# A change to a kernel

A Trainium2 kernel in raw Bass. Each change is traced through the code before it is run; then its result is given, and at the end why.

## The inputs

From the reference program:

~~~python
kernel_name = 'mk_gnn_resnorm_d1_gnn_r8_e929a3'
~~~

The reference program's inputs, by name, type and shape:

~~~text
x: float32 [12500, 64]
src: int32 [412500]
dst: int32 [412500]
edge_attr_18: float32 [412500, 18]
L0_gnn_qkv_w: float32 [64, 128]
L0_gnn_qkv_b: float32 [128]
L0_gnn_k_rpe_w: float32 [18, 32]
L0_gnn_k_rpe_b: float32 [32]
L0_gnn_q_rpe_w: float32 [18, 32]
L0_gnn_q_rpe_b: float32 [32]
L0_gnn_v_rpe_w: float32 [18, 64]
L0_gnn_v_rpe_b: float32 [64]
~~~

## The kernel

This version passes the check below. Parts that the changes do not touch are left out, as marked.

~~~python
import itertools
import math
from contextlib import ExitStack
import numpy as np
import concourse.bass as bass
from concourse import mybir
F32 = mybir.dt.float32
BF16 = mybir.dt.bfloat16
I16 = mybir.dt.int16
I32 = mybir.dt.int32
ALU = mybir.AluOpType
ACT = mybir.ActivationFunctionType
AX = mybir.AxisListType
P = 128
N, E = 12500, 412500
DIM, H, D = 64, 4, 8
DH, VD = H * D, DIM // H
ATTR = 18
NB = math.ceil(N / P)
NN = NB * P
CT = 4
CE = CT * P
NU = 8
NS = 4
NCH = math.ceil(E / (CE * NU)) * NU
EP = NCH * CE
NT = NCH * CT
KV = DH + DIM
REC = KV + H
K0, V0 = H, H + DH
ROW = 104
WP = 101
WG = NCH // WP
# ... lines 34 to 36 left out
BIG = 2.0 ** 100
SUM = 4
RB = 4
QB = 8
# ... lines 41 to 72 stand in the diff
               q_rpe_w, q_rpe_b, v_rpe_w, v_rpe_b, out):
    id_dram = nc.dram_tensor("id_dram", (NCH, 3, CE), I16, kind="Internal").ap()
    kv_dram = nc.dram_tensor("kv_dram", (NN, KV), F32, kind="Internal").ap()
    rec_dram = nc.dram_tensor("rec_dram", (RROWS, ROW), F32, kind="Internal").ap()
    qx_dram = nc.dram_tensor("qx_dram", (NN, QX), F32, kind="Internal").ap()
    with ExitStack() as keep:
        def kept(name, shape, dt=F32):
            return keep.enter_context(nc.sbuf_tensor(name, shape, dt))
        T = dict(
            iota_row=kept("iota_row", [P, P], BF16),
            iota_f=kept("iota_f", [P, P]),
            iota_p=kept("iota_p", [P, 1]),
            ident=kept("ident", [P, P]),
            later=kept("later", [P, P]),
# ... lines 87 to 92 stand in the diff
            crowded=kept("crowded", [1, 1], I32),
            outside=kept("outside", [P, 1]),
            more=kept("more", [1, NB], I32),
            win_row=kept("win_row", [1, NCH], I32),
            flag=kept("flag", [1, 1], I32),
        )
        T["qx"] = kept("qx", [P, NB, QX])
        T["qx_ring"] = [T["qx"][:, k, :] for k in range(QB)]
        first = max(SLOTS[t] for t in RANK_OF[::RB])
        T["rec_0"] = T["qx"][:, QB:NB, :].rearrange("p b f -> p (b f)")[:, 0:first * ROW].rearrange("p (s f) -> p s f", f=ROW)
        T["qx_in"] = [keep.enter_context(nc.semaphore(f"qx_in{k}")) for k in range(QB)]
        T["rec_in_0"] = keep.enter_context(nc.semaphore("rec_in0"))
        digits = keep.enter_context(ExitStack())
        T["lo_f"] = digits.enter_context(nc.sbuf_tensor("lo_f", [P, NT], F32))
        T["hi_f"] = digits.enter_context(nc.sbuf_tensor("hi_f", [P, NT], F32))
        T["src_f"] = digits.enter_context(nc.sbuf_tensor("src_f", [P, NT], F32))
# ... lines 109 to 113 left out
def tables_stage(nc, T, xT, src_lin, src_tiles, dst_lin, dst_tiles, qkv_w, qkv_b, k_rpe_w, k_rpe_b,
                 q_rpe_w, q_rpe_b, v_rpe_w, v_rpe_b, id_dram, kv_dram, rec_dram):
    iota_row, iota_f, iota_p, ident, later = (T[k] for k in ("iota_row", "iota_f", "iota_p", "ident", "later"))
    lo_f, hi_f, src_f, qx, room = (T[k] for k in ("lo_f", "hi_f", "src_f", "qx", "room"))
    base, deg, w_attr, win_row, outside = (T[k] for k in ("base", "deg", "w_attr", "win_row", "outside"))
    GT, NG = 64, 4
    GROUPS = -(-NT // GT)
    ROW_TILES = WG * CT
    COLS = ROW_TILES * NEAR
# ... lines 123 to 126 left out
    with ExitStack() as ctx:
        def sb(name, shape, dt=F32):
            return ctx.enter_context(nc.sbuf_tensor(name, shape, dt))
        def sem(name):
            return ctx.enter_context(nc.semaphore(name))
# ... lines 132 to 159 left out
        incl = sb("incl", [P, NB])
# ... lines 161 to 166 left out
        tail = sb("tail", [P, ROW])
        ps_count = ctx.enter_context(nc.psum_tensor("ps_count", [P, 512], F32))
        ps_hist = ctx.enter_context(nc.psum_tensor("ps_hist", [P, 512], F32))
        ps_row = ctx.enter_context(nc.psum_tensor("ps_row", [P, 512], F32))
        ps_x = [ctx.enter_context(nc.psum_tensor(f"ps_x{i}", [P, 8, P], F32)) for i in range(2)]
# ... lines 172 to 175 left out
        w_zero, consts, pool_consts, room_set = (sem(n) for n in ("w_zero", "consts", "pool_consts", "room_set"))
        steps, near_made, near_done = sem("steps"), sem("near_made"), sem("near_done")
# ... lines 178 to 190 left out
        def _(sp):
# ... lines 192 to 223 left out
            for g in range(NXG):
# ... lines 225 to 234 left out
                if g == 9:
                    sp.wait_ge(ids_made, WG + 2)
# ... lines 237 to 243 left out
        def _(pool):
            pool.iota(iota_i[:, :], pattern=[[1, P]], base=0, channel_multiplier=0).then_inc(pool_consts, 1)
            pool.iota(iota_pi[:, :], pattern=[[0, 1]], base=0, channel_multiplier=1).then_inc(pool_consts, 1)
# ... lines 247 to 250 left out
            pool.memset(ident[:, :], 0.0).then_inc(pool_consts, 1)
            pool.memset(later[:, :], 1.0).then_inc(pool_consts, 1)
            pool.wait_ge(pool_consts, 6)
            pool.affine_select(out=ident[:, :], in_=ident[:, :], compare_op=ALU.not_equal, fill=1.0,
                               base=0, pattern=[[-1, P]], channel_multiplier=1).then_inc(pool_consts, 1)
# ... lines 256 to 261 stand in the diff
            pool.wait_ge(org_in, 16)
            pool.tensor_single_scalar(win_row[:, :], origin[0:1, :].rearrange("p (u j) -> p u j", j=CT)[:, :, 0],
                                      float(NN - WIN), ALU.min).then_inc(wins_made, 1)
            pool.wait_ge(src_in, 16)
            pool.tensor_copy(src_f[:, :], src_i[:, :]).then_inc(src_wide, 1)
# ... lines 267 to 273 stand in the diff
            def step(ins):
                nonlocal n
                n += 1
                ins.then_inc(steps, 1)
                dve.wait_ge(steps, n)
            def window_check():
                by_unit = lambda rows: rows[:, :].rearrange("p (g j) -> p g j", j=CT)
                per_unit = minus_win[:, :].unsqueeze(2).broadcast_to((WP, WG, CT))
# ... lines 282 to 308 left out
            for g in range(GROUPS):
                tiles = min(GT, NT - GT * g)
# ... lines 311 to 369 left out
        def _(pe):
            done = 0
            def node_tiles(n):
                nonlocal done
                for b in range(done, min(done + n, NB)):
# ... lines 375 to 379 left out
                    last = nc.tensor.matmul(ps_x[i][:, b % XG, :], xt[i][:, b % XG * P:(b % XG + 1) * P], w_qkv[:, :],
# ... lines 381 to 388 left out
            for q in range(WP):
# ... lines 390 to 392 left out
                last = nc.tensor.matmul(ps_count[0:WP, 0:COLS], pick_row[:, P - 1 - q:P - 1 - q + WP],
# ... lines 394 to 398 left out
            for g in range(LGROUPS):
                pe.wait_ge(hot_made, g + 1)
                for k in range(LG):
                    c = LG * g + k
                    last = nc.tensor.matmul(ps_hist[:, 0:NB], lo_hots[g % 2][:, k // 2, :, k % 2], hi_counts[g % 2][:, k // 2, :, k % 2],
# ... lines 404 to 412 left out
        def _(act):
            def tables(g):
# ... lines 415 to 419 left out
                act.activation(qx[:, XG * g:XG * (g + 1), 0:DH], ps_x[i][:, 0:XG, 0:DH], ACT.Copy,
                               scale=float(D) ** -0.5).then_inc(x_read, 1)
# ... lines 422 to 440 left out
            for g in range(8, NXG):
                tables(g)
            act.wait_ge(narrowed, 2)
# ... lines 444 to 450 stand in the diff
            return ctx.enter_context(nc.sbuf_tensor(name, shape, dt))
        def sem(name):
            return ctx.enter_context(nc.semaphore(name))
        dst_i = sb("dst_i", [P, NT], I32)
        ids_b = [sb(f"ids_b{c}", [P, 3, CE], I16) for c in range(NU)]
        edge_in = [sb(f"edge_in{c}", [P, CE]) for c in range(NU)]
        w_in = [sb(f"w_in{c}", [P, FEAT]) for c in range(NU)]
        kvg = [sb(f"kvg{c}", [P, CT, KV]) for c in range(NS)]
        dst_x = [sb(f"dst_x{c}", [P, CT], I32) for c in range(NU)]
        lo_hotT = [sb(f"lo_hotT{c}", [P, CE]) for c in range(NS)]
        lo_hot = [sb(f"lo_hot{c}", [P, CT, P], BF16) for c in range(NU)]
# ... lines 462 to 476 stand in the diff
        most = sb("most", [NB, 1])
        more_i = sb("more_i", [NB, 1], I32)
        minus_p = sb("minus_p", [P, 1])
        ident_b = sb("ident_b", [P, P], BF16)
        ones_b = sb("ones_b", [P, P], BF16)
        number_b = sb("number_b", [P, P], BF16)
        later_b = sb("later_b", [P, P], BF16)
        one = sb("one", [P, 1])
        rank = [sb(f"rank{c}", [P, CT]) for c in range(NU)]
        first = [sb(f"first{c}", [P, CT]) for c in range(NU)]
        place_i = [sb(f"place_i{c}", [P, CT], I32) for c in range(NU)]
        recs = [sb(f"recs{c}", [P, CT, REC + DH]) for c in range(NU)]
        qk = [sb(f"qk{i}", [P, CT, DH]) for i in range(NS)]
        def pb(name, shape):
# ... lines 491 to 496 stand in the diff
        biases = sem("biases")
        const_in, consts_up = sem("const_in"), sem("consts_up")
        deg_up, more_steps, more_made, more_out, last_in = (sem(n) for n in ("deg_up", "more_steps", "more_made", "more_out", "last_in"))
        loaded = [sem(f"loaded{c}") for c in range(NU)]
        lo_hotT_made, dst_hotT_made, hots_made, ranked = sem("lo_hotT_made"), sem("dst_hotT_made"), sem("hots_made"), sem("ranked")
# ... lines 502 to 505 left out
        counted, table_ready, looked, placed = sem("counted"), sem("table_ready"), sem("looked"), sem("placed")
        scattered = [sem(f"scattered{c}") for c in range(NU)]
        room_steps = sem("room_steps")
# ... lines 509 to 514 stand in the diff
        LOADED = {False: 0, True: 16 * 3 * (NCH // NU)}
        PARTS = 7
# ... lines 517 to 527 stand in the diff
                step(u, u % NU, u // NU)
        def starts(u, n):
            return isinstance(u, int) and u < n
        def ends(u, n):
            return isinstance(u, int) and u >= NCH - n
        def slot(j, turn, back):
            return (j - back) % NU, turn + (j - back) // NU
        def x_part_in(sp, k):
            b0, b1 = PART * k, PART * (k + 1)
            sp.dma_start(qx[:, b0:b1, DH:DH + DIM], x[P * b0:P * b1, :].rearrange("(b p) f -> p b f", p=P)).then_inc(x_rows, 16)
        def rows_part_out(sp, k):
            b0, b1 = PART * k, PART * (k + 1)
            sp.dma_start(qx_dram[P * b0:P * b1, :].rearrange("(b p) f -> p b f", p=P), qx[:, b0:b1, :]).then_inc(qx_out, 16)
        def load_loop(sp, general):
            z = UNITS[general]
            if general:
                sp.dma_start(dst_i[:, :], dst_tiles).then_inc(dst_in, 16)
            def step(u, j, turn):
                if starts(u, NU) and not general:
                    sp.wait_ge(slots_set[j], 2)
                else:
                    sp.wait_ge(ranked, z + u - NU + 1)
                    sp.wait_ge(feats, z + u - NU + 1)
                at_u = bass.ds(u, 1)
                sp.dma_start(edge_in[j][WIN:WIN + ATTR, :].rearrange("a (j e) -> a j e", j=CT),
                             attr[at_u, :, :].rearrange("u (j a) e -> a (u j) e", j=CT)).then_inc(loaded[j], 16)
                sp.dma_start(ids_b[j][:, :, :], id_dram[at_u, :, :].partition_broadcast(P).rearrange("p a k e -> p (a k) e")).then_inc(loaded[j], 16)
                if not general:
                    w = sp.value_load(win_row[0:1, at_u], min_val=0, max_val=NN - WIN)
                    sp.dma_start(w_in[j][0:WIN, 0:KV], kv_dram[bass.ds(w, WIN), :]).then_inc(loaded[j], 16)
                    if starts(u, NU + PARTS) and u >= NU:
                        x_part_in(sp, u - NU)
                    if ends(u, PARTS):
                        if u == NCH - PARTS:
                            sp.wait_ge(x_rows, 16 * PARTS)
                            sp.wait_ge(based, 1)
                        rows_part_out(sp, u - (NCH - PARTS))
            steps(sp, step)
        def send_loop(pool, general):
# ... lines 567 to 582 left out
            def step(u, j, turn):
                if general:
                    if not starts(u, NS):
                        pool.wait_ge(feats, z + u - NS + 1)
                    gather(u, j, turn)
                if not starts(u, LAG):
                    send(u - LAG, slot(j, turn, LAG)[0])
# ... lines 590 to 593 left out
        def vector_loop(dve, general):
            z = UNITS[general]
            def at_dst(u, j):
                if general:
                    dve.tensor_copy(dst_x[j][:, :], dst_i[:, bass.ds(u * CT, CT)]).then_inc(dst_hotT_made, 1)
            def hots(u, j):
                tiles = bass.ds(u * CT, CT)
                dve.tensor_tensor(lo_hot[j][:, :, :], lo_f[:, tiles].unsqueeze(2).broadcast_to((P, CT, P)),
                                  ps_const[:, 0:1, :].broadcast_to((P, CT, P)), ALU.is_equal)
# ... lines 603 to 615 stand in the diff
            def pick(u, j, m):
                if m == 0:
                    dve.wait_ge(looked, z + u + 1)
                ins = dve.tensor_tensor_reduce(
                    out=picked[j % NS][:, m, :], in0=hi_hot[j][:, m, :], in1=ps_look[j % NS][:, m, 0:NB], scale=1.0, scalar=0.0,
                    op0=ALU.mult, op1=ALU.add, accum_out=first[j][:, m:m + 1])
                if m == CT - 1:
                    ins.then_inc(placed, 1)
            def place(u, j):
                dve.wait_ge(kv_copied, z + u + 1)
                dve.wait_ge(placed, z + u + 1)
                dve.wait_ge(ranked, z + u + 1)
                dve.scalar_tensor_tensor(place_i[j][:, :], first[j][:, :], float(EP + P), rank[j][:, :], ALU.min, ALU.add).then_inc(filled, 1)
                dve.tensor_tensor(qk[j % NS][:, :, :], recs[j][:, :, REC:REC + DH], recs[j][:, :, K0:V0], ALU.mult).then_inc(dotted, 1)
            def total(u, j):
                dve.wait_ge(dotted, z + u + 1)
                dve.tensor_reduce(recs[j][:, :, 0:H], qk[j % NS][:, :, :].rearrange("p j (h d) -> p j h d", h=H),
                                  AX.X, ALU.add).then_inc(totalled, 1)
            def picks(u, j):
                for m in range(CT):
                    pick(u, j, m)
# ... lines 637 to 655 stand in the diff
                prepare(1, 1)
                at = lambda u: u % NU
                for u in range(HEAD - 4):
                    picks(u, at(u))
                    place(u, at(u))
                    total(u, at(u))
                    ranks(u + 1, at(u + 1), (u + 1) // NU)
# ... lines 663 to 667 left out
                for v in (u + 2, u + 3):
                    ranks(v, at(v), v // NU)
                    prepare(v, at(v))
                total(u, at(u))
                picks(u + 1, at(u + 1))
                for v in (u + 4, u + 5):
                    ranks(v, at(v), v // NU)
                    prepare(v, at(v))
                place(u + 1, at(u + 1))
# ... lines 677 to 688 stand in the diff
                    last = nc.tensor.matmul(ps_cnt[:, 0:NB], lo_hot[j][:, m, :], hi_hot[j][:, m, :], start=False, stop=False,
                                            skip_group_check=True)
                last.then_inc(counted, 1)
                pe.wait_ge(lo_hotT_made, z + u + 1)
                if not starts(u, NS):
                    pe.wait_ge(placed, z + u - NS + 1)
                elif u == 1:
                    pe.wait_ge(more_steps, 4 if general else 1)
                for m in range(CT):
                    last = nc.tensor.matmul(ps_look[j % NS][:, m, 0:NB], lo_hotT[j % NS][:, P * m:P * (m + 1)], free_rec[j % 2][:, :],
                                            start=True, stop=True)
                last.then_inc(looked, 1)
                pe.wait_ge(loaded[j], LOADED[general] + LOADS[general] * turn + LOADS[general])
                if general:
                    pe.wait_ge(kv_got[j], 16 * CT * turn + 16 * CT)
                else:
                    pe.wait_ge(dst_hotT_made, u + 1)
                if not starts(u, 2):
                    pe.wait_ge(kv_copied, z + u - 1)
                for m in range(CT):
                    tile = slice(P * m, P * (m + 1))
                    if general:
                        nc.tensor.matmul(ps_feat[j % 2][:, m, :], edge_in[j][WIN:K_ROWS, tile], w_in[j][WIN:K_ROWS, :],
                                         start=True, stop=False)
                        last = nc.tensor.matmul(ps_feat[j % 2][:, m, 0:KV], ident[:, :], kvg[j % NS][:, m, :], start=False, stop=True)
                    else:
# ... lines 715 to 721 stand in the diff
                act.wait_ge(feats, z + u + 1)
                if general or not starts(u, NU):
                    act.wait_ge(scattered[j], (16 * sent[j] if general else 0) + 16 * CT * turn)
                act.activation(recs[j][:, :, K0:REC + DH], ps_feat[j % 2][:, :, :], ACT.Copy).then_inc(kv_copied, 1)
            def offsets(u, j, turn):
                act.wait_ge(loaded[j], LOADED[general] + LOADS[general] * turn + LOADS[general])
                if not starts(u, NS):
                    act.wait_ge(looked, z + u - NS + 1)
                act.activation(lo_hotT[j % NS][:, :], ids_b[j][:, 0, :], ACT.Abs, bias=minus_p[:, 0:1]).then_inc(lo_off, 1)
                if not general:
                    act.activation(edge_in[j][0:WIN, :], ids_b[j][0:WIN, 2, :], ACT.Abs, bias=minus_p[0:WIN, 0:1]).then_inc(dst_off, 1)
            def turned(u, j):
                act.wait_ge(lo_off, z + u + 1)
                act.activation(lo_hotT[j % NS][:, :], lo_hotT[j % NS][:, :], ACT.Relu, scale=-1.0, bias=one[:, 0:1]).then_inc(lo_hotT_made, 1)
# ... lines 736 to 739 left out
            def step(u, j, turn):
                ahead, ahead_turn = slot(j, turn, -2)
                soon = starts(u, 3)
                if not ends(u, 2) and not soon:
                    offsets(u + 2, ahead, ahead_turn)
                act.wait_ge(counted, z + u + 1)
                act.activation(free_rec[(j + 1) % 2][:, :], ps_cnt[:, 0:NB], ACT.Copy).then_inc(table_ready, 1)
                if soon:
                    records(u, j, turn)
                    offsets(u + 2, ahead, ahead_turn)
                if not ends(u, 2):
                    turned(u + 2, ahead)
                if not starts(u, 4):
                    before, before_turn = slot(j, turn, 1)
                    records(u - 1, before, before_turn)
            for u in range(2):
                offsets(u, u, 0)
# ... lines 757 to 788 stand in the diff
                nonlocal n
                n += 1
                ins.then_inc(room_steps, 1)
                dve.wait_ge(room_steps, n)
            step(dve.tensor_tensor(beyond[:, :], ranked_deg[:, :], room[:, :], ALU.is_gt))
            step(dve.reduce_max(any_beyond[:, :], beyond[:, :], AX.X))
            dve.sem_inc(beyond_made, 1)
# ... lines 796 to 798 left out
        def in_doubt(eng, again):
            eng.wait_ge(wrong_made, 2)
# ... lines 801 to 803 left out
        def passes_by_tile(dve, turn):
            dve.wait_ge(deg_up, turn + 1)
            dve.reduce_max(most[:, :], ps_look[1][0:NB, 0, :], AX.X).then_inc(more_steps, 1)
            dve.wait_ge(more_steps, 3 * turn + 1)
# ... lines 808 to 820 left out
        def compare(dve):
            n = 0
            def step(ins):
                nonlocal n
                n += 1
                ins.then_inc(wrong_steps, 1)
                dve.wait_ge(wrong_steps, n)
# ... lines 828 to 835 left out
            dve.sem_inc(wrong_made, 1)
# ... lines 837 to 839 left out
        def again_vector(dve):
            n = 8
            def step(ins):
                nonlocal n
                n += 1
                ins.then_inc(wrong_steps, 1)
                dve.wait_ge(wrong_steps, n)
            step(dve.tensor_copy(deg[:, :], true_deg[:, :]))
            step(dve.memset(beyond[:, :], 1.0))
            step(dve.tensor_tensor_scan(incl[:, :], beyond[:, :], deg[:, :], 0.0, ALU.mult, ALU.add))
            step(dve.tensor_tensor(column[:, :], incl[:, :], deg[:, :], ALU.subtract))
            dve.sem_inc(true_sums, 1)
            dve.wait_ge(true_rows, 1)
            step(dve.tensor_copy(real[:, :], ps_look[0][:, 0, 0:1]))
            dve.tensor_scalar(base[:, :], column[:, :], real[:, 0:1], None, ALU.add).then_inc(true_based, 1)
# ... lines 855 to 867 stand in the diff
            act.activation(free_rec[0][:, :], base[:, :], ACT.Copy).then_inc(table_ready, 1)
            act.wait_ge(qx_out, 16 * PARTS)
            act.activation(qx[:, :, QX - 1:QX].bitcast(I32).rearrange("p b a -> p (b a)"), base[:, :], ACT.Copy).then_inc(based, 1)
# ... lines 871 to 879 left out
        def again_pool(pool):
# ... lines 881 to 883 left out
            for j in range(NU):
                pool.wait_ge(scattered[j], 16 * sent[j] + 16 * CT * (NCH // NU))
# ... lines 886 to 895 left out
        def _(pool):
# ... lines 897 to 912 left out
            pool.wait_ge(T["qx_in"][0], 16)
            pool.indirect_dma_start(T["rec_0"][:, 0:SLOTS[RANK_OF[0]], :].rearrange("p s f -> p (s f)"), None, rec_dram[:, :],
                                    bass.IndirectOffsetOnAxis(T["qx_ring"][0][:, QX - 1:QX].bitcast(I32), 0)).then_inc(T["rec_in_0"], 16)
        @block.vector
        def _(dve):
            dve.memset(edge_in[0][WIN:WIN + 32, :], 1.0).then_inc(slots_set[0], 1)
            dve.tensor_copy(w_in[0][:, :], w_attr[:, :]).then_inc(slots_set[0], 1)
            dve.tensor_scalar(minus_p[:, :], iota_p[:, :], -1.0, None, ALU.mult).then_inc(biases, 1)
            dve.memset(one[:, :], 1.0).then_inc(biases, 1)
            dve.tensor_copy(ident_b[:, :], ident[:, :]).then_inc(const_in, 1)
            dve.memset(ones_b[:, :], 1.0).then_inc(const_in, 1)
            dve.tensor_copy(number_b[:, :], iota_p[:, :].broadcast_to((P, P))).then_inc(const_in, 1)
            dve.tensor_copy(later_b[:, :], later[:, :]).then_inc(const_in, 1)
            dve.wait_ge(consts_up, 1)
            passes_by_tile(dve, 0)
            vector_loop(dve, False)
            compare(dve)
            in_doubt(dve, again_vector)
# ... lines 931 to 937 stand in the diff
                last = nc.tensor.transpose(ps_const[:, k, :], turned[:, :], ident_b[:, :])
            last.then_inc(consts_up, 1)
            tensor_loop(pe, False)
            pe.wait_ge(wrong_made, 1)
            nc.tensor.matmul(ps_look[0][0:1, 0, 0:1], any_wrong[:, 0:1], one_col[:, 0:1], start=True,
                             stop=True).then_inc(wrong_summed, 1)
            in_doubt(pe, again_tensor)
            pe.wait_ge(beyond_made, 1)
            nc.tensor.matmul(ps_look[0][0:1, 0, 0:1], any_beyond[:, 0:1], one_col[:, 0:1], start=True,
                             stop=True).then_inc(beyond_summed, 1)
        @block.scalar
        def _(act):
            act.activation(free_rec[0][:, :], base[:, :], ACT.Copy).then_inc(table_ready, 1)
            act.activation(qx[:, :, QX - 1:QX].bitcast(I32).rearrange("p b a -> p (b a)"), base[:, :], ACT.Copy).then_inc(based, 1)
# ... lines 952 to 954 left out
def attend_stage(nc, T, rec_dram, qx_dram, out):
    iota_row, iota_p, iota_f, ident, base, deg, more = (T[k] for k in ("iota_row", "iota_p", "iota_f", "ident", "base", "deg", "more"))
    ranked_deg, node_i, crowded = (T[k] for k in ("ranked", "node_i", "crowded"))
    with ExitStack() as ctx:
        def sb(name, shape, dt=F32):
            return ctx.enter_context(nc.sbuf_tensor(name, shape, dt))
        def sem(name):
            return ctx.enter_context(nc.semaphore(name))
        def pb(name, shape):
            return ctx.enter_context(nc.psum_tensor(name, shape, F32))
# ... lines 965 to 970 left out
        qx, rec_0, rec_in_0, qx_in = T["qx_ring"], T["rec_0"], T["rec_in_0"], T["qx_in"]
# ... lines 972 to 1052 left out
        def overflow(eng, loop, after=None, before=None):
# ... lines 1054 to 1076 left out
        def _(pool):
# ... lines 1078 to 1108 left out
            def send(b):
                rows = rows_of(b)
# ... lines 1111 to 1133 left out
        def _(pe):
# ... lines 1135 to 1148 left out
            for b in range(NB):
# ... lines 1150 to 1156 left out
                for k in range(0, s, SUM):
                    n = min(SUM, s - k)
                    last = nc.tensor.matmul(ps_sum[i][:, 0:n, :], ident[:, :], msg[i][:, k:k + n, :], start=(k == 0),
# ... lines 1160 to 1162 left out
        def _(dve):
            def chained(sem_of, kept):
                def step(ins):
                    kept[0] += 1
                    ins.then_inc(sem_of, 1)
                    dve.wait_ge(sem_of, kept[1] + kept[0])
# ... lines 1169 to 1250 left out
            def scale(b):
# ... lines 1252 to 1315 left out
        def _(act):
            def exps(p, logits, negated, totals):
                for h in range(H):
                    last = act.activation(p[:, h, :], logits[:, h, :], ACT.Exp, bias=negated[:, h:h + 1],
                                          accum_out=totals[:, h:h + 1])
# ... lines 1321 to 1349 left out
            def statistics(b):
# ... lines 1351 to 1354 left out
                act.activation(spread_out[:, 1, :], row, ACT.Square, bias=minus_mean[:, b:b + 1],
                               accum_out=spread[:, b:b + 1]).then_inc(squared, 1)
# ... lines 1357 to 1424 left out
~~~

## The check

Each version is built for the chip and then run in the instruction-level simulator with its race detector on. The run must end, and the outputs must be finite and agree with the reference within bounds. A version can fail by a data race, a semaphore race, a deadlock, NaN or inf, wrong values, a read of memory that it has not written, or a refusal by the build. The simulator fills memory that was never written with NaN and refuses most reads of bytes that still belong to an earlier tile.

## Change 1, to the kernel above

~~~diff
--- before.py
+++ after.py
@@ -41,32 +41,34 @@
 YB = 42
 SX = 128
 XG = 7
-def slots_by_rank(rows, per_row, mean, risk):
+def slots_by_rank(nodes, per_tile, tiles, mean, risk):
     tail, term, s = [1.0], math.exp(-mean), 0
     while tail[-1] > 1e-15:
         tail.append(max(tail[-1] - term, 0.0))
         s += 1
         term *= mean / s
+    def more_than(k, q):
+        ways = lambda i: math.lgamma(nodes + 1) - math.lgamma(i + 1) - math.lgamma(nodes - i + 1)
+        return sum(math.exp(ways(i) + i * math.log(q) + (nodes - i) * math.log1p(-q)) for i in range(k + 1, min(nodes, k + 3000) + 1))
     slots = []
-    for t in range(per_row):
-        n = 0
-        while True:
-            q = tail[n + 1] if n + 1 < len(tail) else 0.0
-            if rows * sum(math.comb(per_row, k) * q ** k * (1 - q) ** (per_row - k) for k in range(t + 1, per_row + 1)) < risk:
-                break
+    for t in range(tiles):
+        k, n = per_tile * t, 0
+        while n + 1 < len(tail) and tail[n + 1] > 0.0 and (nodes * tail[n + 1] > k + 1 or more_than(k, tail[n + 1]) >= risk):
             n += 1
         slots.append(max(n, 12))
     return slots
-SLOTS = slots_by_rank(P, NB, E / N, 1e-3)
+SLOTS = slots_by_rank(N, P, NB, E / N, 1e-3)
 SMAX, SMIN = max(SLOTS), min(SLOTS)
 RROWS = EP + P + CE
 REAL_TILES = -(-E // P)
 QX = DH + DIM + 1
 NEAR = 7
-KEYS = -(-NB // 8) * 8
+COLS_4 = -(-NB // 4) * 4
+LEAST = P - 2
+ID = 2 ** 14
 AHEAD = RB + 2
 RANK_OF = [NB - 1, NB - 2, NB - 3, *range(NB - 3)]
-assert SMAX + SX + P <= CE and WP * WG == NCH and NCH % NU == 0 and NB % (2 * XG) == 0 and NT % 32 == 0
+assert NN <= ID and SMAX < LEAST and SMAX + SX + P <= CE and WP * WG == NCH and NCH % NU == 0 and NB % (2 * XG) == 0 and NT % 32 == 0
 def row_of(v):
     return v.rearrange("(a n) -> a n", a=1)
 def gnn_kernel(nc, x, xT, src_lin, src_tiles, dst_lin, dst_tiles, attr, qkv_w, qkv_b, k_rpe_w, k_rpe_b,
@@ -87,6 +89,7 @@
             base=kept("base", [P, NB]),
             deg=kept("deg", [P, NB]),
             w_attr=kept("w_attr", [P, FEAT]),
+            nothing=kept("nothing", [P, P], BF16),
             room=kept("room", [P, NB]),
             ranked=kept("ranked_deg", [P, NB]),
             node_i=kept("node_i", [P, NB], I32),
@@ -256,6 +259,7 @@
             pool.affine_select(out=later[:, :], in_=later[:, :], compare_op=ALU.is_gt, fill=0.0,
                                base=0, pattern=[[1, P]], channel_multiplier=-1).then_inc(pool_consts, 1)
             pool.memset(tail[:, :], 0.0).then_inc(tail_zero, 1)
+            pool.memset(T["nothing"][:, :], 0.0).then_inc(room_set, 1)
             changes = [t for t in range(NB) if t == 0 or SLOTS[t] != SLOTS[t - 1]]
             for t0, t1 in zip(changes, changes[1:] + [NB]):
                 pool.memset(room[:, t0:t1], float(SLOTS[t0] + 1)).then_inc(room_set, 1)
@@ -267,7 +271,7 @@
             pool.wait_ge(src_wide, 1)
             pool.wait_ge(wins_made, 1)
             pool.wait_ge(pool_consts, 8)
-            pool.wait_ge(room_set, len(changes))
+            pool.wait_ge(room_set, len(changes) + 1)
         @block.vector
         def _(dve):
             n = 0
@@ -444,7 +448,7 @@
 def sort_stage(nc, T, x, attr, dst_tiles, id_dram, kv_dram, rec_dram, qx_dram):
     iota_p, ident, later = (T[k] for k in ("iota_p", "ident", "later"))
     lo_f, hi_f, src_f, base, w_attr, win_row, flag = (T[k] for k in ("lo_f", "hi_f", "src_f", "base", "w_attr", "win_row", "flag"))
-    deg, more, iota_f, qx = (T[k] for k in ("deg", "more", "iota_f", "qx"))
+    deg, more, iota_f, iota_row, qx = (T[k] for k in ("deg", "more", "iota_f", "iota_row", "qx"))
     room, ranked_deg, node_i, crowded, outside = (T[k] for k in ("room", "ranked", "node_i", "crowded", "outside"))
     with ExitStack() as ctx:
         def sb(name, shape, dt=F32):
@@ -462,15 +466,24 @@
         hi_hot = [sb(f"hi_hot{c}", [P, CT, NB], BF16) for c in range(NU)]
         free_rec = [sb(f"free_rec{i}", [P, NB]) for i in range(2)]
         picked = [sb(f"picked{c}", [P, CT, NB]) for c in range(NS)]
-        matches = [sb(f"matches{c}", [P, CT * (CT + 1) // 2 * P], BF16) for c in range(NS)]
+        matches = [sb(f"matches{c}", [P, CT * (CT + 1) // 2 * P], BF16) for c in range(2)]
         more_dram = nc.dram_tensor("more_dram", (NB,), I32, kind="Internal").ap()
-        by_deg = [dst_i[:, 128 * k:128 * k + KEYS] for k in range(7)]
-        keys = [v[:, 0:NB].bitcast(F32) for v in by_deg[0:2]]
-        in_order = by_deg[2].bitcast(F32)
-        column, beyond = (v[:, 0:NB].bitcast(F32) for v in by_deg[3:5])
-        order_i, high_i = (v[:, 0:NB] for v in by_deg[5:7])
+        PER_TURN = 4
+        PASS_TURNS = COLS_4 // PER_TURN
+        beyond = dst_i[:, 0:NB].bitcast(F32)
+        column = dst_i[:, 128:128 + NB].bitcast(F32)
+        packed, nth_col, tile_col = (sb(n, [P, COLS_4]) for n in ("packed", "nth_col", "tile_col"))
+        before_key, spot = (sb(n, [P, COLS_4 + 1]) for n in ("before_key", "spot"))
+        keys = before_key[:, 1:COLS_4 + 1]
+        four_spots = sb("four_spots", [P, PER_TURN])
+        spot_i, digit_i = (sb(n, [P, COLS_4], I32) for n in ("spot_i", "digit_i"))
+        key_hot = [sb(f"key_hot{i}", [P, P], BF16) for i in range(2)]
+        nth_hot = [sb(f"nth_hot{i}", [P, P]) for i in range(2)]
+        tile_hot = [sb(f"tile_hot{i}", [P, NB]) for i in range(2)]
+        by_key, key_junk = nth_hot
+        rest_b = sb("rest_b", [P, P], BF16)
         real = sb("real", [P, 1])
-        true_deg, incl = (dst_i[:, 128 * k:128 * k + NB].bitcast(F32) for k in (7, 8))
+        true_deg, incl = (dst_i[:, 128 * k:128 * k + NB].bitcast(F32) for k in (2, 3))
         any_wrong = sb("any_wrong", [P, 1])
         any_beyond = sb("any_beyond", [P, 1])
         one_col = sb("one_col", [P, 1])
@@ -491,6 +504,8 @@
             return ctx.enter_context(nc.psum_tensor(name, shape, F32))
         ps_const = ctx.enter_context(nc.psum_tensor("ps_const", [P, 8, P], BF16))
         ps_cnt = pb("ps_cnt", [P, 512])
+        ps_key = ps_cnt[:, P:2 * P]
+        ps_order = ps_cnt[:, 2 * P:2 * P + NB]
         ps_feat = [pb(f"ps_feat{i}", [P, CT, FEAT]) for i in range(2)]
         ps_look = [pb(f"ps_look{c}", [P, CT, P]) for c in range(NS)]
         slots_set, dst_in = [sem(f"slot_set{c}") for c in range(NU)], sem("sort_dst_in")
@@ -509,6 +524,8 @@
         order_steps, beyond_made, beyond_summed, based, x_rows, qx_out = (
             sem(n) for n in ("order_steps", "beyond_made", "beyond_summed", "based", "x_rows", "qx_out"))
         units_sent = sem("units_sent")
+        key_hots, key_sums, found, spots_kept, spot_hots, spot_sums = (
+            sem(n) for n in ("key_hots", "key_sums", "found", "spots_kept", "spot_hots", "spot_sums"))
         wrong_steps, wrong_made, wrong_summed = sem("wrong_steps"), sem("wrong_made"), sem("wrong_summed")
         true_sums, true_rows, true_based = sem("true_sums"), sem("true_rows"), sem("true_based")
         LOADS = {False: 16 * 3, True: 16 * 2}
@@ -517,11 +534,33 @@
         PART = NB // PARTS
         sent = [sum(u * CT + m < REAL_TILES for u in range(c, NCH, NU) for m in range(CT)) for c in range(NU)]
         UNITS = {False: 0, True: NCH}
+        RANKED = 10 + 3 + 5 + 4
         HEAD = 2 * NU
+        BOTH = 2 * COLS_4 + 2
+        ONCE = COLS_4 + 2
         def steps(eng, step, head=True):
             for u in range(HEAD if head else 0):
                 step(u, u % NU, u // NU)
             with eng.Fori(HEAD // NU, NCH // NU - 1) as it:
+                for j in range(NU):
+                    step(NU * it + j, j, it)
+            for u in range(NCH - NU, NCH):
+                step(u, u % NU, u // NU)
+        def steps_with_order(eng, step, one_column, after_pass, at, keep=None):
+            first = HEAD // NU
+            for k in range(3):
+                with eng.Fori(first, first + PASS_TURNS) as it:
+                    for j in range(NU):
+                        of_turn, q = PER_TURN * it - PER_TURN * first, j // 2
+                        column_of_order = None
+                        if j % 2 == at:
+                            column_of_order = lambda: one_column[k](of_turn + q, q % 2, q)
+                        elif keep and k == 1 and j == NU - 1:
+                            column_of_order = lambda: keep(of_turn)
+                        step(NU * it + j, j, it, column_of_order)
+                after_pass[k]()
+                first += PASS_TURNS
+            with eng.Fori(first, NCH // NU - 1) as it:
                 for j in range(NU):
                     step(NU * it + j, j, it)
             for u in range(NCH - NU, NCH):
@@ -603,13 +642,13 @@
                 dve.tensor_tensor(hi_hot[j][:, :, :], hi_f[:, tiles].unsqueeze(2).broadcast_to((P, CT, NB)),
                                   ps_const[:, 0:1, 0:NB].broadcast_to((P, CT, NB)), ALU.is_equal).then_inc(hots_made, 1)
             def ranks(u, j, turn):
-                if general or not starts(u, NS):
-                    dve.wait_ge(ranked, z + u - NS + 1)
+                if general or not starts(u, 2):
+                    dve.wait_ge(ranked, z + u - 1)
                 dve.wait_ge(loaded[j], LOADED[general] + LOADS[general] * turn + LOADS[general])
                 for m in range(CT):
                     before, junk = P * (m + 1), P * (m * (m + 1) // 2)
                     last = dve.scalar_tensor_tensor(
-                        matches[j % NS][:, junk:junk + before], ids_b[j][:, 1, 0:before], src_f[:, bass.ds(u * CT + m, 1)],
+                        matches[j % 2][:, junk:junk + before], ids_b[j][:, 1, 0:before], src_f[:, bass.ds(u * CT + m, 1)],
                         ps_const[:, CT - m:CT + 1, :].rearrange("p a e -> p (a e)"),
                         ALU.is_equal, ALU.mult, accum_out=rank[j][:, m:m + 1])
                 last.then_inc(ranked, 1)
@@ -637,19 +676,74 @@
             def prepare(u, j):
                 at_dst(u, j)
                 hots(u, j)
-            def step(u, j, turn):
+            def step(u, j, turn, column_of_order=None):
                 at = lambda back: slot(j, turn, back)[0]
                 if not ends(u, -2):
                     picks(u - 2, at(2))
                 total(u - 3, at(3))
                 if not ends(u, 2):
                     ranks(u + 2, *slot(j, turn, -2))
+                if column_of_order:
+                    column_of_order()
                 if not ends(u, -2):
                     place(u - 2, at(2))
                 if not ends(u, 2):
                     prepare(u + 2, at(-2))
-                if not general and isinstance(u, int) and u == NCH - NU:
-                    by_degree(dve, 0)
+            turn_of, chain = int(general), [0]
+            def ordered(ins):
+                chain[0] += 1
+                ins.then_inc(order_steps, 1)
+                dve.wait_ge(order_steps, RANKED * turn_of + chain[0])
+            def make_keys():
+                last = slice(NB - 1, NB)
+                ordered(dve.memset(before_key[:, :], 2.0 * P))
+                ordered(dve.memset(packed[:, :], 0.0))
+                ordered(dve.memset(spot[:, :], 0.0))
+                ordered(dve.tensor_scalar(rest_b[:, :], later_b[:, :], -1.0, 1.0, ALU.mult, ALU.add))
+                ordered(dve.tensor_single_scalar(real[:, :], iota_p[:, :], float(N - (NB - 1) * P), ALU.is_lt))
+                ordered(dve.tensor_scalar(packed[:, 0:NB], iota_f[:, 0:NB], float(P), iota_p[:, 0:1], ALU.mult, ALU.add))
+                ordered(dve.tensor_scalar(keys[:, 0:NB], deg[:, :], float(LEAST), 1.0, ALU.min, ALU.add))
+                ordered(dve.tensor_tensor(keys[:, last], keys[:, last], real[:, :], ALU.mult))
+                ordered(dve.scalar_tensor_tensor(packed[:, 0:NB], keys[:, 0:NB], float(ID), packed[:, 0:NB], ALU.mult, ALU.add))
+                ordered(dve.tensor_scalar(keys[:, 0:NB], keys[:, 0:NB], -1.0, float(P - 1), ALU.mult, ALU.add))
+            def key_of(c, i, q):
+                dve.tensor_scalar(key_hot[i][:, :], ps_const[:, 0, :], keys[:, bass.ds(c, 1)], None, ALU.is_equal).then_inc(key_hots, 1)
+            def count_key(c, i, q):
+                dve.wait_ge(key_sums, BOTH * turn_of + 2 + c - 1)
+                key_of(c, i, q)
+            def firsts_of_keys():
+                dve.wait_ge(key_sums, BOTH * turn_of + 2 + COLS_4)
+                ordered(dve.tensor_copy(key_junk[:, :], ps_key))
+                ordered(dve.tensor_tensor_scan(by_key[:, :], ones_b[:, :], key_junk[:, :], 0.0, ALU.mult, ALU.add))
+                ordered(dve.tensor_tensor(ps_key, by_key[:, :], key_junk[:, :], ALU.subtract))
+            def find_spot(c, i, q):
+                dve.wait_ge(key_sums, BOTH * turn_of + 2 + COLS_4 + c)
+                dve.scalar_tensor_tensor(key_junk[:, :], iota_row[:, :], before_key[:, bass.ds(c, 1)], ps_key, ALU.is_equal, ALU.mult,
+                                         accum_out=four_spots[:, q:q + 1]).then_inc(found, 1)
+                key_of(c, i, q)
+            def keep_spots(c):
+                dve.wait_ge(found, COLS_4 * turn_of + c + PER_TURN)
+                dve.tensor_copy(spot[:, bass.ds(c, PER_TURN)], four_spots[:, :]).then_inc(spots_kept, 1)
+            def split_spots():
+                dve.wait_ge(spots_kept, PASS_TURNS * turn_of + PASS_TURNS)
+                ordered(dve.tensor_copy(spot_i[:, :], spot[:, 1:COLS_4 + 1]))
+                ordered(dve.tensor_single_scalar(digit_i[:, :], spot_i[:, :], 7, ALU.arith_shift_right))
+                ordered(dve.tensor_copy(tile_col[:, :], digit_i[:, :]))
+                ordered(dve.tensor_single_scalar(spot_i[:, :], spot_i[:, :], P - 1, ALU.bitwise_and))
+                ordered(dve.tensor_copy(nth_col[:, :], spot_i[:, :]))
+            def put_in_order(c, i, q):
+                at_c = bass.ds(c, 1)
+                dve.wait_ge(spot_sums, ONCE * turn_of + 2 + c - 1)
+                dve.tensor_scalar(nth_hot[i][:, :], ps_const[:, 0, :], nth_col[:, at_c], None, ALU.is_equal)
+                dve.tensor_scalar(tile_hot[i][:, :], ps_const[:, 0, 0:NB], tile_col[:, at_c], packed[:, at_c], ALU.is_equal,
+                                  ALU.mult).then_inc(spot_hots, 1)
+            def take_order():
+                dve.wait_ge(spot_sums, ONCE * turn_of + 2 + COLS_4)
+                ordered(dve.tensor_copy(spot_i[:, 0:NB], ps_order))
+                ordered(dve.tensor_single_scalar(digit_i[:, 0:NB], spot_i[:, 0:NB], int(math.log2(ID)), ALU.arith_shift_right))
+                ordered(dve.tensor_copy(ranked_deg[:, :], digit_i[:, 0:NB]))
+                ordered(dve.tensor_single_scalar(node_i[:, :], spot_i[:, 0:NB], ID - 1, ALU.bitwise_and))
+                assert chain[0] == RANKED, chain
             def head():
                 prepare(0, 0)
                 ranks(0, 0, 0)
@@ -677,12 +771,26 @@
             if general:
                 dve.wait_ge(dst_in, 16)
             head()
-            steps(dve, step, False)
+            make_keys()
+            steps_with_order(dve, step, (count_key, find_spot, put_in_order), (firsts_of_keys, split_spots, take_order), 0, keep_spots)
             for u in range(NCH, NCH + 3):
                 step(u, u % NU, u // NU)
         def tensor_loop(pe, general):
             z = UNITS[general]
-            def step(u, j, turn):
+            turn_of = int(general)
+            def count_key(c, i, q):
+                pe.wait_ge(key_hots, 2 * COLS_4 * turn_of + c + 1)
+                nc.tensor.matmul(ps_key, ones_b[:, :], key_hot[i][:, :], start=False, stop=False, skip_group_check=True).then_inc(key_sums, 1)
+            def key_before(c, i, q):
+                pe.wait_ge(key_hots, 2 * COLS_4 * turn_of + COLS_4 + c + 1)
+                pe.wait_ge(found, COLS_4 * turn_of + c + 1)
+                nc.tensor.matmul(ps_key, rest_b[:, :], key_hot[1 - i][:, :], start=False, stop=False, skip_group_check=True)
+                nc.tensor.matmul(ps_key, later_b[:, :], key_hot[i][:, :], start=False, stop=False, skip_group_check=True).then_inc(key_sums, 1)
+            def put_in_order(c, i, q):
+                pe.wait_ge(spot_hots, COLS_4 * turn_of + c + 1)
+                nc.tensor.matmul(ps_order, nth_hot[i][:, :], tile_hot[i][:, :], start=False, stop=False,
+                                 skip_group_check=True).then_inc(spot_sums, 1)
+            def step(u, j, turn, column_of_order=None):
                 pe.wait_ge(hots_made, z + u + 1)
                 pe.wait_ge(table_ready, (NCH + 1 if general else 0) + u + 1)
                 for m in range(CT):
@@ -715,7 +823,11 @@
                         last = nc.tensor.matmul(ps_feat[j % 2][:, m, :], edge_in[j][0:K_ROWS, tile], w_in[j][0:K_ROWS, :],
                                                 start=True, stop=True)
                 last.then_inc(feats, 1)
-            steps(pe, step)
+                if column_of_order:
+                    column_of_order()
+            for u in range(HEAD):
+                step(u, u % NU, u // NU)
+            steps_with_order(pe, step, (count_key, key_before, put_in_order), (lambda: None,) * 3, 1)
         def scalar_loop(act, general):
             z = UNITS[general]
             def records(u, j, turn):
@@ -757,32 +869,6 @@
                 turned(u, u)
             steps(act, step)
             records(NCH - 1, (NCH - 1) % NU, NCH // NU - 1)
-        RANKED = 5 + 2 * (KEYS // 8) - 1 + 6
-        def by_degree(dve, turn):
-            n = RANKED * turn
-            def step(ins):
-                nonlocal n
-                n += 1
-                ins.then_inc(order_steps, 1)
-                dve.wait_ge(order_steps, n)
-            last = slice(NB - 1, NB)
-            step(dve.tensor_single_scalar(real[:, :], iota_p[:, :], float(N - (NB - 1) * P), ALU.is_lt))
-            step(dve.tensor_scalar(column[:, :], deg[:, :], 1.0, 1023.0, ALU.add, ALU.min))
-            step(dve.scalar_tensor_tensor(keys[0][:, :], column[:, :], float(P), iota_f[:, 0:NB], ALU.mult, ALU.add))
-            step(dve.tensor_scalar(keys[0][:, last], keys[0][:, last], -float(NB - 1), real[:, 0:1], ALU.add, ALU.mult))
-            step(dve.tensor_single_scalar(keys[0][:, last], keys[0][:, last], float(NB - 1), ALU.add))
-            for k in range(KEYS // 8):
-                eight = in_order[:, 8 * k:8 * k + 8]
-                step(dve.max(out=eight, in_=keys[k % 2][:, :]))
-                if k < KEYS // 8 - 1:
-                    step(dve.match_replace(out=keys[(k + 1) % 2][:, :], in_to_replace=eight, in_values=keys[k % 2][:, :], imm_value=-1.0))
-            step(dve.tensor_copy(order_i[:, :], in_order[:, 0:NB]))
-            step(dve.tensor_single_scalar(high_i[:, :], order_i[:, :], 7, ALU.arith_shift_right))
-            step(dve.tensor_copy(ranked_deg[:, :], high_i[:, :]))
-            step(dve.tensor_single_scalar(order_i[:, :], order_i[:, :], P - 1, ALU.bitwise_and))
-            step(dve.tensor_copy(column[:, :], order_i[:, :]))
-            step(dve.tensor_scalar(node_i[:, :], column[:, :], float(P), iota_p[:, 0:1], ALU.mult, ALU.add))
-            assert n == RANKED * turn + RANKED
         def within_room(dve):
             n = 0
             def step(ins):
@@ -855,13 +941,19 @@
             passes_by_tile(dve, 1)
             dve.wait_ge(true_based, 1)
             vector_loop(dve, True)
-            by_degree(dve, 1)
+        def open_counts(pe):
+            every = iota_row[:, :].unsqueeze(1).broadcast_to((P, 4, P))
+            nc.tensor.matmul(ps_cnt[:, :].rearrange("p (a e) -> p a e", a=4), T["nothing"][:, :], every, start=True, stop=False,
+                             skip_group_check=True)
+            nc.tensor.matmul(ps_cnt[:, 0:NB], ident[:, :], base[:, :], start=False, stop=False, skip_group_check=True)
+            pe.sem_inc(key_sums, 2)
+            pe.sem_inc(spot_sums, 2)
         def again_tensor(pe):
             pe.wait_ge(true_sums, 1)
             nc.tensor.matmul(ps_look[0][:, 0, 0:1], later[:, :], incl[:, NB - 1:NB], start=True, stop=True).then_inc(true_rows, 1)
             nc.tensor.transpose(ps_look[1][0:NB, 0, :], deg[:, :], ident[:, :]).then_inc(deg_up, 1)
             pe.wait_ge(true_based, 1)
-            nc.tensor.matmul(ps_cnt[:, 0:NB], ident[:, :], base[:, :], start=True, stop=False, skip_group_check=True)
+            open_counts(pe)
             tensor_loop(pe, True)
         def again_scalar(act):
             act.wait_ge(true_based, 1)
@@ -931,7 +1023,7 @@
             within_room(dve)
         @block.tensor
         def _(pe):
-            nc.tensor.matmul(ps_cnt[:, 0:NB], ident[:, :], base[:, :], start=True, stop=False, skip_group_check=True)
+            open_counts(pe)
             nc.tensor.transpose(ps_look[1][0:NB, 0, :], deg[:, :], ident[:, :]).then_inc(deg_up, 1)
             pe.wait_ge(const_in, 4)
             for k, turned in enumerate((number_b,) + (ones_b,) * (CT - 1) + (later_b,)):
~~~

### Trace

1. Diff, in order.
 - `slots_by_rank` is redone for ranks over all nodes; `COLS_4`, `LEAST`, `ID` replace `KEYS`.
 - `nothing` ([P,P] bf16, kept) is added, with a memset on `room_set` and a wait of `len(changes) + 1`.
 - `matches` goes from 4 buffers to 2; SBUF tiles for a counting sort are added; four `dst_i` views move.
 - `ps_key = ps_cnt[:, P:2 * P]` and `ps_order = ps_cnt[:, 2 * P:2 * P + NB]` are views of the `ps_cnt` tensor.
 - Six semaphores, `RANKED`, `BOTH`, `ONCE` and `steps_with_order` are added.
 - The `ranks` wait becomes `z + u - 1`.
 - The vector and tensor loops gain a column hook; `by_degree` goes.
 - `open_counts` opens the `ps_cnt` bank for both runs.

2. Constants. NB = 98, NCH = 808, COLS_4 = 100, PASS_TURNS = 25, HEAD = 16. The passes run turns 2..26, 27..51, 52..76, then a plain loop 77..99, then units 800..807. That covers every unit once. `NN <= ID` is 12544 <= 16384. The largest packed value is at most 127*16384 + 16383, below 2^24, so fp32 holds it. The largest slot count for a mean of 33 lies in the sixties, so the assertions hold.

3. `nothing`: the pool writes it, increments `room_set`, and waits for the larger count. `0 * iota_row` is a clean zero, so `open_counts` writes zeros in all 512 columns after clearing the bits. The PSUM page of the Trainium skill says a start clears bits over the whole bank and later matmuls accumulate where the bit is set. All 512 bits are set, so accumulation of `base`, key counts and order is right. `firsts_of_keys` writes `ps_key` from VectorE; bits stay set, so later matmuls add to that seed.

4. Does `matches` with two buffers overlap? `ranks(u)` waits `ranked >= u - 1`, so units up to u-2, the previous user, are complete. Closed.

5. `order_steps`: make_keys 10, firsts 3, split 5, take 4; the sum 22 equals `RANKED`. The RAW chains in `make_keys` all pass through `ordered`.

6. Pass 1, `key_hot` reuse. `count_key` waits `key_sums >= 2 + c - 1`. c=0 needs 1, c=1 needs 2, both met by `pe.sem_inc(key_sums, 2)`; c=2 needs 3, the matmul of column 0. c=50 needs 51, columns 0..48; c=99 needs 100, columns 0..97. The previous user of the slot is always done. The total per run is 2 + 100 + 100 = `BOTH`, so run two lines up. `spot_sums` gives 102 = `ONCE`. Could different increments meet one wait? All increments are PE's, and each matmul first waits for the matching `key_hots`, so the counts are determined.

7. Pass 2. `find_spot(c)` waits `102 + c`, reads `before_key[:, c]`, the key of column c-1, then writes `key_hot[i]`. PE `key_before(c)` waits `key_hots >= 100 + c + 1` and `found >= c + 1`, then adds `rest_b` with column c-1 and `later_b` with column c. At c=0, `key_hot[1]` holds column 99, whose key is 256, hence zeros. At c=1, `ps_key` holds starts plus earlier partitions of column 0, as needed. At c=99 the key is column 98's 256, giving zero. `key_hot[c % 2]` was last read as rest by `key_before(c - 1)`, which `102 + c` covers. The values are right.

8. `four_spots`: `keep_spots` waits `found >= c + 4` at j=7. Does the next turn's `find_spot` overwrite it early? Between them `total` waits on `dotted` from a `place` issued after `keep_spots` on the same queue. The PSUM page states VectorE's queue is strict FIFO. Closed.

9. Pass 3: `nth_hot[i]`, `tile_hot[i]` are guarded by `spot_sums >= 2 + c - 1`, as in step 6. `split_spots` waits `spots_kept` 25. `take_order` waits 102. Columns 98 and 99 have packed 0 and add nothing.

10. Deadlock? PE's column hook at odd j waits for VectorE's hook at j-1; VectorE at unit u waits for PE's hook at u-1. PE's unit u-1 needs `hots_made` from VectorE step u-3 and `kv_copied` for unit u-3. No cycle appears.

11. Operands: `firsts_of_keys` reads at most one PSUM tensor per instruction; VectorE writes fp32 to PSUM; scalars are fp32. SBUF growth is about 5.6 KB, less 5120 B from `matches`: roughly half a KB net, and the total cannot be formed.

12. PSUM banks. `ps_cnt` is [P,512] fp32, exactly one 2 KiB bank; `ps_const`, `ps_cnt`, two `ps_feat` and four `ps_look` fill all eight. So `ps_key`, `ps_order` and the running counts `ps_cnt[:, 0:NB]` share a bank and all quadrants. Is VectorE's read in `find_spot` ordered against PE's count matmuls? Take u = 218, c = 1, VectorE step j=2. VectorE waits `key_sums >= 103`, from PE's hook at unit 217. PE then goes to unit 218: it waits `hots_made >= 219` (VectorE step 216) and `table_ready >= 219` (ScalarE), then writes `ps_cnt[:, 0:NB]`. Neither wait involves VectorE's find at step 218. PE waits for `found` only in its hook at 219, after two units of count matmuls. So VectorE reads columns 128..255 while PE may write columns 0..97 of that bank.

13. ScalarE too: it copies `ps_cnt[:, 0:NB]` after `counted`. PE's hook at the end of that unit writes `ps_key` without waiting for the next `table_ready`; VectorE's read is also unordered against ScalarE's. `firsts_of_keys` and `take_order` touch the bank while PE runs on. The PSUM page says any two of these engines on one bank and quadrant collide even at disjoint columns.

14. Weighing. Arithmetic, counts and slot reuse close. What stays open is the unordered sharing of the `ps_cnt` bank by PE, ScalarE and VectorE through three passes. Byte ranges are disjoint, so the outcome depends on the check working by bank. The forecast is a race by PSUM bank conflict, first near VectorE's `ps_key` accesses or the PE key matmuls, with a pass as the alternative.

Verdict before the run: it fails with a data race (chance of passing: 45 in 100).

### Result

The version failed with a data race.

~~~text
PsumBankConflict: PSUM bank conflict (core 0): PE WRITE(ps_cnt) and the earlier Activation READ(ps_cnt) both use PSUM bank 1, partitions 0-31, and nothing orders them: the earlier instruction is Activation instruction #154 and engine PE is only synchronized with Activation instructions through #151.
Prior Instruction I-11716 : ACT Activation wait:S[counted]>=R[Activation_tmp_11713] out=[dt.float32@free_rec0_set:[[98, 128], [1, 98]]] in=[dt.float32@ps_cnt_set:[[512, 128], [1, 98]], 0, 1, 0] func=ActivationFunctionType.Copy  update:S[table_ready]++1
Current Instruction I-9004 :  PE Matmult wait:S[key_hots]>=R[PE_tmp_9001] out=[dt.float32@ps_cnt_set+128:[[512, 128], [1, 128]]] in=[dt.bfloat16@key_hot0_set:[[128, 128], [1, 128]], dt.bfloat16@ones_b_set:[[128, 128], [1, 128]]] start_tensor_calc=False stop_tensor_calc=False tile_size=(128, 128) tile_position=(0, 0)  update:S[key_sums]++1
~~~

## Trying a fix

Step 13 found this: PE instruction I-9004, the `ps_key` matmul of `count_key`, lacks a wait on `table_ready` for Activation #154, I-11716, the `free_rec` copy from `ps_cnt`. Steps 12 and 13 name the VectorE openings; PE must also hold its counts for `find_spot`, `firsts_of_keys` and `take_order`.

~~~diff
--- before.py
+++ after.py
@@ -547,5 +547,5 @@
             for u in range(NCH - NU, NCH):
                 step(u, u % NU, u // NU)
-        def steps_with_order(eng, step, one_column, after_pass, at, keep=None):
+        def steps_with_order(eng, step, one_column, after_pass, at, keep=None, before=None):
             first = HEAD // NU
             for k in range(3):
@@ -554,4 +554,6 @@
                         of_turn, q = PER_TURN * it - PER_TURN * first, j // 2
                         column_of_order = None
+                        if before and k == 1 and j % 2 == 0:
+                            before(of_turn + q)
                         if j % 2 == at:
                             column_of_order = lambda: one_column[k](of_turn + q, q % 2, q)
@@ -782,7 +784,10 @@
                 pe.wait_ge(key_hots, 2 * COLS_4 * turn_of + c + 1)
                 nc.tensor.matmul(ps_key, ones_b[:, :], key_hot[i][:, :], start=False, stop=False, skip_group_check=True).then_inc(key_sums, 1)
+            def spot_read(c):
+                pe.wait_ge(found, COLS_4 * turn_of + c + 1)
+            def order_read():
+                pe.wait_ge(order_steps, RANKED * turn_of + RANKED)
             def key_before(c, i, q):
                 pe.wait_ge(key_hots, 2 * COLS_4 * turn_of + COLS_4 + c + 1)
-                pe.wait_ge(found, COLS_4 * turn_of + c + 1)
                 nc.tensor.matmul(ps_key, rest_b[:, :], key_hot[1 - i][:, :], start=False, stop=False, skip_group_check=True)
                 nc.tensor.matmul(ps_key, later_b[:, :], key_hot[i][:, :], start=False, stop=False, skip_group_check=True).then_inc(key_sums, 1)
@@ -825,8 +830,10 @@
                 last.then_inc(feats, 1)
                 if column_of_order:
+                    pe.wait_ge(table_ready, (NCH + 1 if general else 0) + u + 2)
                     column_of_order()
             for u in range(HEAD):
                 step(u, u % NU, u // NU)
-            steps_with_order(pe, step, (count_key, key_before, put_in_order), (lambda: None,) * 3, 1)
+            steps_with_order(pe, step, (count_key, key_before, put_in_order), (lambda: None, lambda: None, order_read), 1,
+                             before=spot_read)
         def scalar_loop(act, general):
             z = UNITS[general]
~~~

Each PE hook now follows the ScalarE copy of its unit. In pass 2 PE holds the even unit's counts until `found` reaches `c + 1`, which also covers `firsts_of_keys`; after pass 3 it waits for all 22 order steps. VectorE reaches these points with PE work of earlier units only, so no cycle appears. The remaining risk is a second fault hidden behind the first, or a left-out wait that closes a cycle. Chance of passing: 80 in 100.

The patched version passed the check.

The pass confirms that the waits on `table_ready`, `found` and `order_steps` order the shared bank for the check, with no deadlock; the patched version was not run on a chip. It is a cure: the order and the counting sort stay. It gives up overlap: in the second pass PE's counts of each even unit wait for `find_spot`. No run tested the `found` or `order_steps` wait alone.

## Why change 1 failed

The rule is the message's, and the PSUM page's: two engines on one bank and quadrant collide even at disjoint columns. Before the change only the counts used this bank, ordered by `counted` and `table_ready`. That page says an error and mostly wrong read data follow when the two accesses coincide, so on a chip the outputs could be wrong.

The trace in hindsight. The forecast was right. Step 13 decided it: PE's hook "writes `ps_key` without waiting for the next `table_ready`", which is the reported pair.

Step 10 is partly false: "VectorE at unit u waits for PE's hook at u-1" holds in the second pass, where `find_spot` waits 102 + c. In the first and third passes the wait is `2 + c - 1`, met by column c-2, whose PE hook is at u-3.

Step 2's "sixties" is not computed. Step 12's eight banks use `FEAT`, whose definition is left out; the ScalarE copy of 128 columns supports it.

The result settles step 14's doubt whether the check works by bank. The VectorE conflicts of steps 12 and 13 are not in the message; the patched version orders them too, while the bank stays shared.

To carry over. When a change packs a new accumulator into free columns of a PSUM bank already in use, check by bank and quadrant that any two accesses by different engines, old or new, reads included, are ordered; disjoint columns do not help.
